# A change to a kernel

A Trainium2 kernel in Tile. Each change is traced through the code before it is run; then its result is given, and at the end why.

## The inputs

From the reference program:

~~~python
kernel_name = 'mk_gnn_preln_d1_gnn_r8_719f78'
~~~

The reference program's inputs, by name, type and shape:

~~~text
x: float32 [12500, 128]
src: int32 [212500]
dst: int32 [212500]
edge_attr_128: float32 [212500, 128]
edge_weight1: float32 [212500, 1]
L0_gnn_Wq: float32 [128, 128]
L0_gnn_bq: float32 [128]
L0_gnn_Wk: float32 [128, 128]
L0_gnn_bk: float32 [128]
L0_gnn_Wv: float32 [128, 128]
L0_gnn_bv: float32 [128]
L0_gnn_Wo: float32 [128, 128]
L0_gnn_bo: float32 [128]
L0_gnn_lam: float32 []
~~~

## The kernel

This version passes the check below. Parts that the changes do not touch are left out, as marked.

~~~python
from contextlib import ExitStack
import concourse.bass as bass
import concourse.tile as tile
from concourse import mybir
from concourse._compat import with_exitstack
F32 = mybir.dt.float32
BF = mybir.dt.bfloat16
I32 = mybir.dt.int32
AF = mybir.ActivationFunctionType
ALU = mybir.AluOpType
AX = mybir.AxisListType
PSUM = bass.MemoryType.PSUM
DRAM = bass.MemoryType.DRAM
HEADS = 8
DIM = 16
# ... lines 16 to 20 left out
def general_path(ctx: ExitStack, tc: tile.TileContext, x, src, dst, edge_attr,
                              edge_weight, Wq, bq, Wk, bk, Wv, bv, Wo, bo, lam, out):
    nc = tc.nc
    N, F = x.shape
    E = src.shape[0]
    P = 128
# ... lines 27 to 32 left out
    B = 4
# ... lines 34 to 52 left out
    nc.vector.tensor_scalar(ident_hi, ident, float(P), None, op0=ALU.mult)
# ... lines 54 to 57 left out
    slots = consts.tile([P, P], BF, name="slots")
    nc.gpsimd.iota(slots, pattern=[[1, P]], base=0, channel_multiplier=0,
                   allow_small_or_imprecise_dtypes=True)
# ... lines 61 to 72 left out
    for lo in range(0, NH, NPART):
# ... lines 74 to 87 left out
    with tc.tile_pool(name="wload", bufs=2) as wload, \
            tc.tile_pool(name="wps", bufs=2, space=PSUM) as wps:
# ... lines 90 to 105 left out
    with tc.tile_pool(name="prep", bufs=1) as prep:
# ... lines 107 to 120 left out
        nc.sync.dma_start(lam_sb, lam[None, :].to_broadcast([P, 1]))
        nc.gpsimd.tensor_tensor(att, weight, lam_sb.to_broadcast([P, J + 1]), op=ALU.pow)
# ... lines 123 to 135 left out
    with tc.tile_pool(name="node", bufs=2) as node, \
            tc.tile_pool(name="node_ps", bufs=2, space=PSUM) as node_ps, \
            tc.tile_pool(name="hist", bufs=4) as hist, \
            tc.tile_pool(name="hist_ps", bufs=1, space=PSUM) as hist_ps:
        for lo in range(0, NH, NPART):
# ... lines 141 to 173 left out
        nc.vector.tensor_tensor_scan(upto, degree, zeros, 0.0, op0=ALU.add, op1=ALU.add)
        before_ps = hist_ps.tile([P, 1], F32, name="before_ps")
        nc.tensor.matmul(before_ps, later, upto[:, NH - 1:NH], start=True, stop=True)
        before = hist.tile([P, 1], F32, name="before", bufs=1)
        nc.vector.tensor_copy(before, before_ps)
        nc.vector.tensor_scalar(end, upto, before, None, op0=ALU.add)
# ... lines 180 to 192 left out
    with tc.tile_pool(name="work", bufs=3) as work, \
            tc.tile_pool(name="tables", bufs=3) as tables, \
            tc.tile_pool(name="edge_ps", bufs=1, space=PSUM) as edge_ps:
        whole = edge_attr[:J * P, :].rearrange("(p j) f -> p j f", p=P)
        table = start
        for j, nb, p in groups:
            ea = work.tile([P, B, F], F32, name="ea", bufs=4)
# ... lines 200 to 203 left out
            qq = work.tile([P, B, 2, F], F32, name="qq", bufs=4)
# ... lines 205 to 209 left out
            oh_lo, oh_hi = one_hots(work, j, nb, p)
# ... lines 211 to 213 left out
            for b in range(nb):
# ... lines 215 to 217 left out
                nc.tensor.matmul(same_ps[:p, b, :p], lo_b[:p, j + b:j + b + 1].to_broadcast([p, p]),
                                 ident_b[:p, :p], start=True, stop=False)
                nc.tensor.matmul(same_ps[:p, b, :p], hi_b[:p, j + b:j + b + 1].to_broadcast([p, p]),
                                 ident_hi[:p, :p], start=False, stop=True)
            loT = work.tile([P, B, P], F32, name="loT", bufs=2)
# ... lines 223 to 225 left out
            at = work.tile([P, 2, B], F32, name="at")
            for b in range(nb):
# ... lines 228 to 230 left out
                same = work.tile([P, P], F32, name="same", bufs=2)
# ... lines 232 to 235 left out
            for b in range(nb):
                own = work.tile([P, NH], F32, name="own", bufs=2)
# ... lines 238 to 240 left out
            place = work.tile([P, B], I32, name="place")
            nc.vector.tensor_add(place[:p, :nb], at[:p, 0, :nb], at[:p, 1, :nb])
            row = to_rows(work, place[:p, :nb], [p, nb], "row")
            eT_ps = edge_ps.tile([P, B, P], F32, name="eT_ps", bufs=2)
            for b in range(nb):
                nc.tensor.transpose(eT_ps[:, b, :p], ea[:p, b, :], ident[:p, :p])
            eT = work.tile([P, B, P], F32, name="eT", bufs=2)
            nc.scalar.copy(eT[:, :nb, :p], eT_ps[:, :nb, :p])
            k_ps = edge_ps.tile([P, B, F], F32, name="k_ps", bufs=2)
            nc.tensor.matmul(k_ps[:p, :nb, :], ones[:, :p], bk_row[:, :nb, :], start=True, stop=False)
            for b in range(nb):
                nc.tensor.matmul(k_ps[:p, b, :], eT[:, b, :p], wk, start=False, stop=(b == nb - 1))
            prod = work.tile([P, B, 3, F], F32, name="prod", bufs=2)
            nc.vector.tensor_mul(prod[:p, :nb, 0:2, :], qq[:p, :nb, :, :],
                                 k_ps[:p, :nb, None, :].to_broadcast([p, nb, 2, F]))
            nc.vector.tensor_mul(prod[:p, :nb, 2, :], qq[:p, :nb, 0, :], qq[:p, :nb, 1, :])
            line = work.tile([P, B, R], F32, name="line")
            nc.vector.tensor_reduce(line[:p, :nb, :LOG],
                                    prod[:p, :nb].rearrange("p b i (h d) -> p b (i h) d", d=DIM),
                                    AX.X, ALU.add)
            nc.scalar.copy(line[:p, :nb, ATT], att[:p, j:j + nb])
            nc.scalar.copy(line[:p, :nb, DST:],
                           dst_f[:p, j:j + nb, None].to_broadcast([p, nb, R - DST]))
# ... lines 264 to 274 left out
    with tc.tile_pool(name="scan", bufs=2) as scan, \
            tc.tile_pool(name="scan_ps", bufs=2, space=PSUM) as scan_ps, \
            tc.tile_pool(name="back_ps", bufs=2, space=PSUM) as back_ps:
        last_d, last_m, last_den, last_num = None, None, None, None
        for s in range(NS):
            ls = scan.tile([P, 4, C, R], F32, name="ls", bufs=3)
            nc.sync.dma_start(ls.rearrange("p g c r -> p g (c r)"), lists[s])
            for c0 in range(0, C, NB):
# ... lines 283 to 285 left out
                for to, lo, n in ((logit, 0, R), (weight, ATT, 1), (node_id, DST, 1)):
                    nc.gpsimd.tensor_copy(
                        to.rearrange("p c (g r) -> p g c r", g=4),
                        ls[:, :, c0:c0 + NB, lo:lo + n].to_broadcast([P, 4, NB, R]))
# ... lines 290 to 310 left out
                nc.vector.tensor_tensor_scan(m[:, 1:], far, l_ps, m[:, 0:1], op0=ALU.add, op1=ALU.max)
                fall = scan.tile([P, W], F32, name="fall")
                nc.gpsimd.tensor_tensor(fall, m[:, :W], far, op=ALU.add)
# ... lines 314 to 323 left out
                nc.vector.tensor_tensor_scan(den, keep, e, 0.0 if last_den is None else last_den,
                                             op0=ALU.mult, op1=ALU.add)
                nc.vector.tensor_tensor_scan(num, keep, ew, 0.0 if last_num is None else last_num,
                                             op0=ALU.mult, op1=ALU.add)
# ... lines 328 to 338 left out
    with tc.tile_pool(name="ends", bufs=1) as ends, \
            tc.tile_pool(name="fin", bufs=2) as fin, \
            tc.tile_pool(name="fin_ps", bufs=2, space=PSUM) as fin_ps:
# ... lines 342 to 344 left out
        some = ends.tile([P, NH], F32, name="some")
        nc.vector.tensor_scalar(some, degree, 0.0, None, op0=ALU.is_gt)
        for g in range(4):
# ... lines 348 to 352 left out
            nc.vector.scalar_tensor_tensor(spot[:, g, :], e_g, -1.0, valid[:, g, :], op0=ALU.add,
                                           op1=ALU.mult)
        nc.vector.tensor_scalar(pen, valid, -1.0, FAR, op0=ALU.add, op1=ALU.mult)
        rows = to_rows(ends, spot, [P, 4, NH], "rows")
        for lo in range(0, NH, NFIN):
# ... lines 358 to 365 left out
            for g in range(4):
                m_g = st[:, :, g, 0:LOG]
                nc.vector.tensor_add(m_g, m_g,
                                     pen[:, g, part, None].to_broadcast([P, NFIN, LOG]))
# ... lines 370 to 391 left out
            nc.vector.tensor_mul(score, score,
                                 some[:, part, None].to_broadcast([P, NFIN, HEADS]))
            h = fin.tile([P, NFIN, F], F32, name="h")
            nc.vector.tensor_mul(h.rearrange("p n (h d) -> p (n h) d", d=DIM),
                                 v_sb[:, part, :].rearrange("p n (h d) -> p (n h) d", d=DIM),
                                 score.rearrange("p n h -> p (n h)")[:, :, None]
                                 .to_broadcast([P, NFIN * HEADS, DIM]))
# ... lines 399 to 420 left out
def ordered_path(ctx: ExitStack, tc: tile.TileContext, flag, x, src, dst, edge_attr, edge_weight,
                 Wq, bq, Wk, bk, Wv, bv, Wo, bo, lam, out):
    nc = tc.nc
    N, F = x.shape
    E = src.shape[0]
    P = 128
    NI = -(-N // P)
    NP = P * NI
    BE, JN = 512, 4
    NB = -(-E // BE)
    S = 5
    T = (NB + S - 1) // S
    G = T - 1
# ... lines 434 to 436 left out
    EL = E - (NB - 1) * BE
# ... lines 438 to 443 left out
    NU, CU = NI // 2, 7
# ... lines 445 to 454 left out
        of = parts_of(u)
# ... lines 456 to 473 left out
    nc.vector.tensor_reduce(third, threes, AX.X, ALU.add)
    before = consts.tile([P, 1], F32, name="before")
# ... lines 476 to 482 left out
    bv3, bk3, bo3 = [b3[:, i, None, :].to_broadcast([3, JN, F]) for i in range(3)]
# ... lines 484 to 504 left out
    def pin(inst):
        engine = str(inst.ins.engine)
        if engine in pinned:
            tc.add_manual_dep(inst.ins, pinned[engine], mybir.DependencyInfo(
                mybir.DependencyClass.NoSync, mybir.DependencyReason.DATA), reason="in order")
        pinned[engine] = inst.ins.name
        return inst
# ... lines 512 to 516 left out
    qqs, st, eas, behind, base_v = {}, {}, {}, {}, {}
    def block_rows(t):
        lo = t if t < G else t - 1
# ... lines 520 to 524 left out
        lo = t * BE
        of = bass.AP(far_d.tensor, far_d.offset + lo, [[G * BE, S], [0, H3], [1, BE + 1]])
# ... lines 527 to 531 left out
    def fetch_places(t, of=range(S)):
        if t >= G:
            return
        at, part = block_rows(t)
        if 0 in of:
            st[t]["relb"] = load.tile([K3, S, BE], BF, name="relb")
        for s in of:
            pin(nc.sync.dma_start(st[t]["relb"][:, s, :],
                                  rel_d[part].rearrange("(s b) e -> s b e", b=G)
                                  [None, s, at, :].to_broadcast([K3, BE])))
    def fetch_rows(t, of=range(S)):
# ... lines 543 to 555 left out
    def gather(g):
        if g < end:
# ... lines 558 to 567 left out
            qqs[g] = qq
# ... lines 569 to 591 left out
    with tc.tile_pool(name="prep", bufs=1) as prep, \
            tc.tile_pool(name="node", bufs=2) as node, \
            tc.tile_pool(name="prep_ps", bufs=2, space=PSUM) as prep_ps, \
            tc.tile_pool(name="node_ps", bufs=3, space=PSUM) as node_ps:
        lam_sb = prep.tile([RW, 1], F32, name="lam_sb")
        pin(nc.sync.dma_start(lam_sb, lam[None, :].to_broadcast([RW, 1])))
# ... lines 598 to 608 left out
        for lo, hi in zip(LOADS, LOADS[1:]):
            nodes_in(xq[:, 2 * lo:2 * hi, :], lo, hi - lo, nc.sync)
            if lo == 0:
                pin(nc.sync.dma_start(bq_all, bq[None, :].to_broadcast([P, F])))
# ... lines 613 to 639 left out
        with tc.If(lam_v != 0x3F800000):
            nc.gpsimd.tensor_tensor(weight, weight, lam_sb.to_broadcast([RW, RC]), op=ALU.pow)
# ... lines 642 to 650 left out
        def turn_edges(of, to, which=range(RB)):
# ... lines 652 to 662 left out
            return prep.tile([P, RC], BF, name="of", bufs=2)[:RW]
# ... lines 664 to 672 left out
        def edges_3():
# ... lines 674 to 677 left out
            for a in range(RB):
                part = rel[:, a * BE:(a + 1) * BE]
                pin(nc.vector.tensor_scalar(part, part, base_c[:, a:a + 1], 1.0, op0=ALU.subtract,
                                            op1=ALU.add))
# ... lines 682 to 688 left out
        def edges_5():
            bad = got["bad"] = prep.tile([RW, 1], F32, name="bad")
            pin(nc.vector.tensor_reduce(bad, got["step"][:, :RC], AX.X, ALU.min))
# ... lines 692 to 698 left out
        def biases():
            terms = prep.tile([1, 3, 3, F], BF, name="terms", tag="terms")
            rest = prep.tile([1, 3, F], F32, name="rest")
            pin(nc.vector.tensor_copy(terms[:, 0], b_row))
            pin(nc.vector.tensor_sub(rest, b_row, terms[:, 0]))
            pin(nc.vector.tensor_copy(terms[:, 1], rest))
            pin(nc.vector.tensor_sub(terms[:, 2], rest, terms[:, 1]))
            for i in range(3):
                pin(nc.sync.dma_start(b3[i:i + 1], terms[:, i]))
        def statistics(lo, hi):
# ... lines 709 to 713 left out
            total, apart, sq = sums3[:, 0], sums3[:, 1], sums3[:, 2]
            pin(nc.vector.tensor_add(total, stats[:, :, 1], stats[:, :, 4]))
            pin(nc.vector.tensor_sub(apart, stats[:, :, 1], stats[:, :, 4]))
            pin(nc.vector.tensor_add(sq, stats[:, :, 2], stats[:, :, 5]))
            pin(nc.vector.scalar_tensor_tensor(apart, apart, F / 4.0, apart, op0=ALU.mult,
                                               op1=ALU.mult))
            pin(nc.vector.tensor_add(sq, sq, apart))
# ... lines 721 to 742 left out
        def nodes_q(g):
            n = len(tiles_of(g))
            q_ps = node_ps.tile([P, JN, F], F32, name="q_ps")
            for b in range(n):
                pin(nc.tensor.matmul(q_ps[:, b, :], hTs[g][:, b, :], wq, start=(b == 0),
                                     stop=(b == n - 1)))
            q = xq[:, g * JN:g * JN + n, :]
            pin(nc.vector.tensor_add(q, q_ps[:, :n], bq_all[:, None, :].to_broadcast([P, n, F])))
            pin(nc.sync.dma_start(units(q_table, g * 2, n // 2, F),
                                  q.rearrange("p (u k) f -> p u (k f)", k=2)))
            del hTs[g]
        q3s = {}
        def terms_q(g):
# ... lines 756 to 762 left out
            if g > 0:
                n = len(tiles_of(g - 1))
                q = xq[:, (g - 1) * JN:(g - 1) * JN + n, :]
                q3 = q3s.pop(g - 1)
# ... lines 767 to 776 left out
        def measure(upto):
            while parts and parts[0][0] < (upto + 1) * JN:
                measured.append(statistics(*parts.pop(0)))
        def ready(upto):
            while measured and measured[0][0] < (upto + 1) * JN:
                scale(*measured.pop(0))
# ... lines 783 to 813 left out
        nc.vector.tensor_reduce(found[:, 0:1], bad_ps[:, :RW], AX.X, ALU.min)
# ... lines 815 to 822 left out
        nc.vector.tensor_reduce(found[:, 6:7], head_f[:, 1:].rearrange("o t s -> o (t s)"), AX.X, ALU.min)
        nc.vector.tensor_scalar(found[:, 6:7], found[:, 6:7], 0.5, None, op0=ALU.is_lt)
        nc.vector.tensor_sub(top_f, top_f, base_f)
        nc.vector.tensor_reduce(found[:, 1:2], top_f.rearrange("o t s -> o (t s)"), AX.X, ALU.max)
# ... lines 827 to 829 left out
        nc.vector.tensor_reduce(found[:, 2:3], halo[:, 1:S], AX.X, ALU.max)
        nc.vector.tensor_sub(halo[:, 0:S - 2], base_f[:, 1, 2:S], base_f[:, 0, 1:S - 1])
        nc.vector.tensor_scalar(halo[:, 0:S - 2], halo[:, 0:S - 2], float(W) - 0.5, None, op0=ALU.is_lt)
        nc.vector.tensor_reduce(found[:, 3:4], halo[:, 0:S - 2], AX.X, ALU.max)
        far = top_f
        nc.vector.tensor_sub(far, base_f, due)
        nc.vector.tensor_reduce(found[:, 4:5], far, AX.XY, ALU.min)
        nc.vector.tensor_scalar(found[:, 4:5], found[:, 4:5], -float(NEAR), None, op0=ALU.is_lt)
        nc.vector.tensor_reduce(found[:, 5:6], far[:, 0:2], AX.XY, ALU.max)
        nc.vector.tensor_scalar(found[:, 5:6], found[:, 5:6], float(NEAR), None, op0=ALU.is_gt)
        nc.vector.tensor_reduce(found[:, 7:8], found[:, 0:7], AX.X, ALU.max)
# ... lines 841 to 853 left out
        pin(nc.vector.tensor_scalar(den, den, 1e-30, None, op0=ALU.max))
        pin(nc.vector.reciprocal(den, den))
        pin(nc.vector.tensor_mul(num, num, den))
        pin(nc.vector.tensor_add(score, num[:, :, 0:HEADS], num[:, :, HEADS:2 * HEADS]))
        pin(nc.vector.tensor_add(score, score, num[:, :, 2 * HEADS:]))
    class Nodes:
        def __init__(self, of):
            self.of = of
            self.n = 2 * len(of)
            self.h = self.hT = None
        def load_x(self, to=None):
            self.x = fin.tile([P, JN, F], F32, name="x_in", bufs=5) if to is None else to
            for i, u in enumerate(self.of):
                unit_in(self.x[:, 2 * i:2 * i + 2, :], u)
        def load_sums(self, to=None, more=None):
            self.ab = fin.tile([P, JN, 2, 2 * H3], F32, name="ab", bufs=3) if to is None else to
            for i, u in enumerate(self.of):
                both = slice(2 * i, 2 * i + 2)
                of = parts_of(u)
                def rows(s):
                    return (sums[s][u * UN:(u + 1) * UN].rearrange("(p k) i c -> p k (i c)", p=P))
                pin(nc.sync.dma_start(self.ab[:, both].rearrange("p k i c -> p k (i c)"), rows(of[0])))
                if len(of) > 1:
                    pin(nc.scalar.dma_start(more[:, both].rearrange("p k i c -> p k (i c)"), rows(of[1])))
        def normalize(self, lo, hi):
            if lo == 0 and self.h is None:
                self.h = fin.tile([P, JN, F], F32, name="h", bufs=4)
            for b in range(lo, min(hi, self.n)):
                n = 2 * self.of[b // 2] + b % 2
                pin(nc.scalar.activation(self.h[:, b, :], self.x[:, b, :], AF.Relu,
                                         bias=shift[:, n:n + 1], scale=inv[:, n:n + 1]))
        def scores(self):
            n = self.n
            score = self.score = fin.tile([P, JN, HEADS], F32, name="score")
            scores_of(self.ab[:, :n], score[:, :n])
        def turn(self, to):
            for b in range(self.n):
                pin(nc.tensor.transpose(to[:, b, :], self.h[:, b, :], ident))
            if self.hT is None:
                self.hT = fin.tile([P, JN, P], F32, name="hT")
            pin(nc.scalar.copy(self.hT[:, :self.n], to[:, :self.n]))
        def product(self, to, bias, w):
            pin(nc.tensor.matmul(to[:, :self.n, :], ones3, bias[:, :self.n, :], start=True, stop=False))
            for b in range(self.n):
                pin(nc.tensor.matmul(to[:, b, :], self.hT[:, b, :], w, start=False,
                                     stop=(b == self.n - 1)))
        def project_v(self, to):
            self.held = to
            self.product(to, bv3, wv)
        def weigh(self, to):
            pin(nc.vector.tensor_mul(
                self.h[:, :self.n, :].rearrange("p n (h d) -> p (n h) d", d=DIM),
                to[:, :self.n, :].rearrange("p n (h d) -> p (n h) d", d=DIM),
                self.score[:, :self.n, :].rearrange("p n h -> p (n h)")[:, :, None]
                .to_broadcast([P, self.n * HEADS, DIM])))
        def project_o(self, to):
            n = self.n
            self.product(to, bo3, wo)
            o = self.h[:, :n]
            self.held = to
            pin(nc.scalar.activation(o, to[:, :n], AF.Copy, scale=SLOPE))
        def add_x(self, engine):
            n, to = self.n, self.held
            o, y = self.h[:, :n], self.x[:, :n]
            pin(nc.vector.tensor_max(o, o, to[:, :n]))
            pin(engine.tensor_add(y, o, y))
        def store(self):
            for i, u in enumerate(self.of):
                y = self.x[:, 2 * i:2 * i + 2, :].rearrange("p k f -> p (k f)")
                if u < NU - 1:
                    pin(nc.sync.dma_start(units(out, u, 1, F)[:, 0, :], y))
                else:
                    pin(nc.sync.dma_start(out[u * UN:, :].rearrange("(p k) f -> p (k f)", k=2),
                                          y[:LAST, :]))
    pairs, todo = {}, sorted((stored_at(u), u) for u in range(NU) if stored_at(u) is not None)
    for t in range(0, T - 1, 2):
        if len(todo) > 1 and todo[1][0] <= t:
            pairs[t] = Nodes([todo.pop(0)[1], todo.pop(0)[1]])
    rest = [u for _, u in todo] + [u for u in range(NU) if stored_at(u) is None]
    rest = [Nodes(rest[i:i + 2]) for i in range(0, len(rest), 2)]
# ... lines 934 to 940 stand in the diff
                d = st[g // S]["relb"][:, g % S, :]
                pin(nc.scalar.activation(d, d, AF.Abs, bias=before[:K3]))
                pin(nc.scalar.activation(oh, d, AF.Relu, bias=1.0, scale=-1.0))
        def turn(g):
            eT_ps = ps.tile([P, JN, P], F32, name="eT_ps", bufs=1)
            for j in range(JN):
                pin(nc.tensor.transpose(eT_ps[:, j, :], eas[g // S][:, g % S, j * F:(j + 1) * F], ident))
            eT = work.tile([P, JN, P], F32, name="eT", bufs=3)
# ... lines 949 to 955 stand in the diff
                                     stop=(j == JN - 1)))
# ... lines 957 to 963 stand in the diff
            qds[g] = work.tile([P, JN, F], F32, name="qd")
            pin(nc.scalar.copy(qds[g], qd_ps))
            del ohs[g]
        def logits(g):
# ... lines 968 to 981 stand in the diff
            ends_t.append(scan.tile([K4, P], BF, name=f"ends_t{i + 2}", bufs=1))
            nc.vector.memset(ends_t[-1][0:1, :], 1.0)
        def small(shape, name):
            return ps.tile(shape, F32, name=name, tag="small", bufs=3)
        l_end = scan.tile([R, HEAD], F32, name="l_end", bufs=1)
        nc.vector.memset(l_end, 0.0)
        def turn_logits(t):
            l_ps = small([R, P, JN], "l_ps")
            for j in range(JN):
                pin(nc.tensor.transpose(l_ps[:, :, j], lTs[t][:, j].rearrange("p s c -> p (s c)"),
                                        ident))
            st[t]["l"] = l_ps.rearrange("r p j -> r (p j)")
            if t == 0:
                l_few = scan.tile([R, HEAD], F32, name="l_few", bufs=1)
                pin(nc.scalar.copy(l_few, st[t]["l"][:, :HEAD]))
                pin(nc.sync.dma_start(l_end[:R - H3, :], l_few[H3:, :]))
        def logits_few():
            eT_ps = small([P, EL], "few_ps")
            pin(nc.tensor.transpose(eT_ps, few["ea"], ident[:EL, :EL]))
            eT = scan.tile([P, EL], F32, name="few_eT", bufs=1)
            pin(nc.scalar.copy(eT, eT_ps))
            k_ps = small([EL, F], "few_ps")
            pin(nc.tensor.matmul(k_ps, ones3[:, :EL], b3[:, 1, :], start=True, stop=False))
            pin(nc.tensor.matmul(k_ps, eT, wk, start=False, stop=True))
            prod = scan.tile([EL, 3, F], F32, name="few_prod", bufs=1)
            for i in range(2):
                pin(nc.vector.tensor_mul(prod[:, 2 * i, :], few["q"][:, i, :], k_ps))
            pin(nc.vector.tensor_mul(prod[:, 1, :], few["q"][:, 0, :], few["q"][:, 1, :]))
            l = scan.tile([EL, H3], F32, name="few_l", bufs=1)
            pin(nc.vector.tensor_reduce(l, prod.rearrange("p i (h d) -> p (i h) d", d=DIM), AX.X,
                                        ALU.add))
            l_ps = small([H3, EL], "few_ps")
            pin(nc.tensor.transpose(l_ps, l, ident[:EL, :EL]))
            lT = scan.tile([H3, EL], F32, name="few_lT", bufs=1)
            pin(nc.scalar.copy(lT, l_ps))
            pin(nc.sync.dma_start(l_end[R - H3:, :EL], lT))
        def scan_on(t):
            d = st[t]
            n = BE if t < G else HEAD
            u = d["u"] = scan.tile([R, BE], F32, name="u", bufs=3)
            pin(nc.vector.tensor_tensor_scan(u[:, :n], d["far"][:, :n], d["l"] if t < G else l_end,
                                             last.get("u", -FAR), op0=ALU.add, op1=ALU.max))
            last["u"] = u[:, BE - 1:]
            if t > 0:
                head = st[t - 1]["head"] = scan.tile([R, HEAD], F32, name="head")
                pin(nc.vector.tensor_tensor_scan(head[:, ::-1], d["far"][:, HEAD:0:-1],
                                                 u[:, HEAD - 1::-1], -FAR, op0=ALU.add, op1=ALU.max))
        def scan_back(t):
            d = st[t]
            if t < G:
                m = d["m"] = scan.tile([R, BE], F32, name="m")
                pin(nc.vector.tensor_tensor_scan(m[:, ::-1], d["far"][:, BE:0:-1], d["u"][:, ::-1],
                                                 d["head"][:, 0:1], op0=ALU.add, op1=ALU.max))
            else:
                head = st[t - 1]["head"]
                m = d["m"] = scan.tile([R, HEAD], F32, name="m_end", bufs=1)
                pin(nc.vector.tensor_sub(m, head, l_end))
        def turn_max(t):
            d = st[t]
            n, width = (P, BE) if t < G else (HEAD // JN, HEAD)
            m_ps = d["mT"] = small([P, JN, R], "m_ps")
            for j in range(JN):
                pin(nc.tensor.transpose(m_ps[:n, j, :], d["m"][:, j:width:JN], ident[:R, :R]))
        def powers(t):
            d = st[t]
            back = d["back"] = work.tile([P, JN, S, 2, H3], F32, name="back")
            mT = d["mT"].rearrange("p j (s c) -> p j s c", s=S)
            if t < G:
                e = back[:, :, :, 0, :]
                pin(nc.vector.tensor_sub(e, lTs[t], mT))
                pin(nc.scalar.activation(e, e, AF.Exp, scale=SCALE))
                del lTs[t]
            else:
                n = HEAD // JN
                pin(nc.scalar.activation(back[:n, :, :, 0, :], mT[:n], AF.Exp, scale=-SCALE))
        def weigh_powers(t):
            at, part = block_rows(t)
            att = att_t[:, part, :].rearrange("p (s b) j -> p j s b", b=G)[:, :, :, at:at + 1]
            back = st[t]["back"]
            n = P if t < G else HEAD // JN
            pin(nc.vector.tensor_mul(back[:n, :, :, 1, :], back[:n, :, :, 0, :],
                                     att[:n].to_broadcast([n, JN, S, H3])))
# ... lines 1064 to 1068 left out
        def show_ends(t):
            sel = st[t]["sel"] = work.tile([P, JN, S, W], F32, name="sel", bufs=3)
# ... lines 1071 to 1077 left out
        trios = [(0, (0, 1, 2)), (S - 3, (1, 2))]
        def to_rows(t):
            d = st[t]
            n = P if t < G else HEAD // JN
            w_ps = small([3 * W, 2, 3, 2 * H3], "w_ps")
            for i, (lo, _) in enumerate(trios):
                for j in range(JN):
                    pin(nc.tensor.matmul(w_ps[:, i].rearrange("p s c -> p (s c)"),
                                         d["sel"][:n, j, lo:lo + 3, :].rearrange("p s w -> p (s w)"),
                                         d["back"][:n, j, lo:lo + 3].rearrange("p s i c -> p (s i c)"),
                                         start=(i == 0 and j == 0), stop=(i == 1 and j == JN - 1)))
            rows = work.tile([3 * W, 2, 3, 2 * H3], F32, name="rows")
            pin(nc.scalar.copy(rows, w_ps))
            d["rows"] = rows
        def put_rows(t, of=range(S)):
            for i, (lo, own) in enumerate(trios):
                for k in own:
                    s = lo + k
                    if s not in of:
                        continue
                    first = 1 if t == 0 and s > 0 else 0
                    upto = 1 if t == T - 1 and s < S - 1 else W
                    pin(nc.sync.dma_start(
                        sums[s][first:NP][bass.ds(base_v[t][s], upto - first), t % 2, :],
                        st[t]["rows"][k * W + first:k * W + upto, i, k, :]))
            if S - 1 in of:
                del st[t], base_v[t]
        def later(f, t, *more):
            if 0 <= t < T:
                f(t, *more)
        def nodes_before(t, s):
            new, old = pairs.get(t - t % 2), pairs.get(t - t % 2 - 2)
            if new and t % 2 == 1 and s == 4:
                new.project_v(small([P, JN, F], "node_ps"))
            if old and t % 2 == 0 and s == 4:
                old.project_o(small([P, JN, F], "node_ps"))
        def nodes_between(t, s):
            new, old = pairs.get(t - t % 2), pairs.get(t - t % 2 - 2)
            even = t % 2 == 0
            if new and even and s == 0:
                new.load_x()
            if new and even and s == 2:
                new.normalize(0, 2)
            if new and even and s == 3:
                new.load_sums()
                new.normalize(2, 4)
            if new and not even and s == 0:
                new.scores()
            if new and not even and s == 1:
                new.turn(small([P, JN, P], "node_ps"))
            if new and not even and s == 4:
                new.weigh(new.held)
            if old and even and s == (1 if t < T else 2):
                old.turn(small([P, JN, P], "node_ps"))
            if old and even and s == 4:
                old.add_x(nc.vector)
            if old and not even and s == 0:
                old.store()
        starts = (0, 1, 3, 4, 6)
        assert len(rest) <= len(starts)
        late, turned = {}, {2: (0, 1), 5: (2, 3), 7: (4,)}
        def halves(n=2):
            return [gath.tile([P, JN, F], F32, name="qq") for _ in range(n)]
        def begin_rest(at):
            if at in turned:
                late.update(zip(turned[at], halves(len(turned[at]))))
            for r, (of, begin) in enumerate(zip(rest, starts)):
                if at == begin:
                    to, of.h = halves()
                    of.load_x(to)
                if at == begin + 2:
                    of.normalize(0, 4)
                if at == begin + 3:
                    of.hT = late[r]
                    of.turn(small([P, JN, P], "node_ps"))
            if at == LOOK - 1:
                for of in rest:
                    of.more = None
                    if any(len(parts_of(u)) > 1 for u in of.of):
                        more = gath.tile([P, JN, F], F32, name="qq").rearrange("p j f -> p (j f)")
# ... lines 1158 to 1166 stand in the diff
        fetch_places(1)
        fetch_rows(1)
        one_hots(0)
        turn(0)
        spread_q(0)
        project(0)
        turn(1)
        one_hots(1)
        one_hots(2)
        for g in range(end):
            s, t = g % S, g // S
            nodes_before(t, s)
            gather(g + LOOK)
            if s == 0:
                fetch_edges(t + 1)
            if g + 1 < end:
                spread_q(g + 1)
                behind[g + 1, 0] = pinned[products]
                project(g + 1)
                behind[g + 1, 1] = pinned[products]
            if g + 2 < end:
                turn(g + 2)
                behind[g + 1, 2] = pinned[products]
            logits(g)
            one_hots(g + 3)
            if s == 0:
                if t > 0:
                    turn_logits(t - 1)
                    scan_on(t - 1)
                later(select, t - 2)
            elif s == 1:
                later(scan_back, t - 2)
                if t == 1:
                    logits_few()
            elif s == 2:
                later(turn_max, t - 2)
                later(powers, t - 2)
            elif s == 3:
                later(show_ends, t - 2)
                later(weigh_powers, t - 2)
                fetch(t + 2)
            else:
                later(to_rows, t - 2)
            ahead, k = (t + 2, s - 3) if s > 2 else (t + 1, s + 2)
            if ahead > 1:
                fetch_rows(ahead, [k])
                fetch_places(ahead, [k])
            later(put_rows, t - 2 if s == 4 else t - 3, [(s + 1) % S])
            if t == G - 1:
                if 0 < s < 4:
                    select(G - 3 + s)
                elif s == 4:
                    for i in (G - 2, G - 1, G):
                        show_ends(i)
            behind[g + 1, 3] = pinned[products]
            nodes_between(t, s)
            begin_rest(g - (end - LOOK))
            if g < S:
                of = [u for u in range(NU) if g in parts_of(u)]
                pin(nc.scalar.dma_start(
                    sums[g][of[0] * UN:(of[0] + len(of)) * UN].rearrange(
                        "(n p) i c -> p n (i c)", p=P),
                    blank[:, None, :].to_broadcast([P, 2 * len(of), 2 * 2 * H3])))
        leaving, last_pair = pairs[G - 3], pairs[G - 1]
        leaving.store()
        put_rows(G - 3, range(1, S))
        turn_logits(G - 1)
# ... lines 1234 to 1241 stand in the diff
        scan_back(G - 1)
        turn_max(G - 1)
        scan_back(G)
        turn_max(G)
        for t in (G - 2, G - 1, G):
            powers(t)
        for t in (G - 2, G - 1, G):
            weigh_powers(t)
        last_pair.weigh(last_pair.held)
        for t in (G - 2, G - 1, G):
            to_rows(t)
# ... lines 1253 to 1260 stand in the diff
        last_pair.store()
        ab = ends_ab[:, :sum(of.n for of in rest)]
        for r, of in enumerate(rest):
            if of.more is not None:
                some = ends_ab[:, r * JN:r * JN + of.n]
                pin(nc.vector.tensor_add(some, some, of.more))
        score = scan.tile([P, len(rest) * JN, HEADS], F32, name="end_score", bufs=1)
        scores_of(ab, score[:, :ab.shape[1]])
        for r, of in enumerate(rest):
            of.score = score[:, r * JN:(r + 1) * JN]
        for r in range(len(rest) + 2):
            if r < len(rest):
                rest[r].weigh(rest[r].held)
            if 0 <= r - 1 < len(rest):
                rest[r - 1].turn(small([P, JN, P], "node_ps"))
            if 0 <= r - 2:
                rest[r - 2].project_o(small([P, JN, F], "node_ps"))
                rest[r - 2].add_x(nc.vector)
                rest[r - 2].store()
@with_exitstack
def kernel_body(ctx: ExitStack, tc: tile.TileContext, x, src, dst, edge_attr,
                              edge_weight, Wq, bq, Wk, bk, Wv, bv, Wo, bo, lam, out):
    nc = tc.nc
    given = (x, src, dst, edge_attr, edge_weight, Wq, bq, Wk, bk, Wv, bv, Wo, bo, lam, out)
    flags = ctx.enter_context(tc.tile_pool(name="flags", bufs=1))
    flag = flags.tile([1, 1], I32, name="flag")
    ordered_path(tc, flag, *given)
    other = nc.values_load(flag[0:1, 0:1], min_val=0, max_val=1)
    with tc.If(other != 0):
        general_path(tc, *given)
_INS = ['x', 'src', 'dst', 'edge_attr_128', 'edge_weight1', 'L0_gnn_Wq', 'L0_gnn_bq', 'L0_gnn_Wk',
        'L0_gnn_bk', 'L0_gnn_Wv', 'L0_gnn_bv', 'L0_gnn_Wo', 'L0_gnn_bo', 'L0_gnn_lam']
_OUTS = [((12500, 128), 'float32')]
def kernel(**inputs):
    import numpy as _np
    import concourse.bacc as _bacc
    import concourse.tile as _tile
    from concourse import mybir as _mybir
    from concourse.bass_utils import run_bass_kernel_spmd as _run
    nc = _bacc.Bacc("TRN2", target_bir_lowering=False, num_devices=1)
    arrays, args = {}, []
    for name in _INS:
        a = _np.ascontiguousarray(inputs[name])
        arrays[f"in_{name}_dram"] = a
        args.append(nc.dram_tensor(f"in_{name}_dram", a.shape, _mybir.dt.from_np(a.dtype), kind="ExternalInput").ap())
    for i, (shape, dtype) in enumerate(_OUTS):
        dt = _mybir.dt.from_np(_np.dtype(dtype))
        args.append(nc.dram_tensor(f"out_{i}_dram", shape, dt, kind="ExternalOutput").ap())
    with _tile.TileContext(nc) as tc:
        kernel_body(tc, *args)
    r = _run(nc, [arrays], core_ids=[0])
    got = tuple(r.results[0][f"out_{i}_dram"] for i in range(len(_OUTS)))
    return got[0]
~~~

## The check

Each version is built for the chip and then run in the instruction-level simulator with its race detector on. The run must end, and the outputs must be finite and agree with the reference within bounds. A version can fail by a data race, a semaphore race, a deadlock, NaN or inf, wrong values, a read of memory that it has not written, or a refusal by the build. The simulator fills memory that was never written with NaN and refuses most reads of bytes that still belong to an earlier tile. Tile gives a tile its slot at its first write; tiles of one tag take their slots in the order in which the code first writes them, while other ready work may be reordered; a deadlock over slots is found when the kernel is built. The race detector takes semaphore waits and drains, with what follows from them, as order. Queue order serves between TensorE's matmuls and transposes, except in the row-tile case below; on another engine it does not order a compute instruction's write after an earlier compute instruction's read, whatever the distance. It also counts as data races, when nothing orders them, two engines on one PSUM bank and 32-partition quadrant, reads included; two matmuls from different row tiles of one tiling mode into one bank and quadrant; and two Pool instructions in which different Q7 cores both read or both write the same 16 partitions, the cores being counted from each operand's start partition. A wait on an engine's compute instruction covers its earlier compute instructions. Most reads of SBUF or PSUM bytes last written under another tensor's name are refused, padding included.

## Change 1, to the kernel above

~~~diff
--- before.py
+++ after.py
@@ -934,7 +934,11 @@
     with tc.tile_pool(name="work", bufs=2) as work, \
             tc.tile_pool(name="scan", bufs=2) as scan, \
             tc.tile_pool(name="ps", bufs=1, space=PSUM) as ps:
-        ks, eTs, qds, q_ps, ohs, lTs = {}, {}, {}, {}, {}, {}
+        kqs, eTs, qds, ohs, lTs, prods = {}, {}, {}, {}, {}, {}
+        def bank(g, i):
+            if g not in kqs:
+                kqs[g] = ps.tile([P, 2, JN, F], F32, name="kq_ps", bufs=2)
+            return kqs[g][:, i]
         def one_hots(g):
             if g < end:
                 oh = ohs[g] = work.tile([K3, BE], BF, name="oh", bufs=5)
@@ -949,7 +953,7 @@
             pin(nc.scalar.copy(eT, eT_ps))
             eTs[g] = eT
         def project(g):
-            k_ps = ks[g] = ps.tile([P, JN, F], F32, name="k_ps", bufs=2)
+            k_ps = bank(g, 0)
             pin(nc.tensor.matmul(k_ps, ones3, bk3, start=True, stop=False))
             for j in range(JN):
                 pin(nc.tensor.matmul(k_ps[:, j, :], eTs[g][:, j, :], wk, start=False,
@@ -957,7 +961,7 @@
             del eTs[g]
         def spread_q(g):
             s, d = g % S, st[g // S]
-            qd_ps = q_ps[g] = ps.tile([P, JN, F], F32, name="qd_ps", bufs=2)
+            qd_ps = bank(g, 1)
             for j in range(JN):
                 pin(nc.tensor.matmul(qd_ps[:, j, :], ohs[g][:, j * P:(j + 1) * P],
                                      d["win"][:, s, :], start=(j == 0), stop=(j == JN - 1)))
@@ -968,14 +972,20 @@
             s, t = g % S, g // S
             if s == 0:
                 lTs[t] = scan.tile([P, JN, S, H3], F32, name="lT", bufs=4)
-            prod = work.tile([P, JN, 3, F], F32, name="prod")
-            pin(nc.vector.tensor_mul(prod[:, :, 2, :], qds[g], ks[g]))
-            pin(nc.vector.tensor_mul(prod[:, :, 1, :], qqs[g], q_ps[g]))
-            pin(nc.vector.tensor_mul(prod[:, :, 0, :], qqs[g], ks[g]))
-            pin(nc.vector.tensor_reduce(lTs[t][:, :, s, :],
-                                        prod.rearrange("p j i (h d) -> p j (i h) d", d=DIM), AX.X,
-                                        ALU.add))
-            del ks[g], qds[g], q_ps[g], qqs[g]
+            if s % 2 == 0:
+                prods[0] = work.tile([P, JN, 2, 3, F], F32, name="prod", bufs=1)
+            prod = prods[0][:, :, s % 2]
+            pin(nc.vector.tensor_mul(prod[:, :, 2, :], qds[g], kqs[g][:, 0]))
+            pin(nc.vector.tensor_mul(prod[:, :, 0:2, :],
+                                     qqs[g][:, :, None, :].to_broadcast([P, JN, 2, F]),
+                                     kqs[g].rearrange("p i j f -> p j i f")))
+            if s % 2 == 1 or s == S - 1:
+                lo = s - s % 2
+                pin(nc.vector.tensor_reduce(
+                    lTs[t][:, :, lo:s + 1, :].rearrange("p j s c -> p j (s c)"),
+                    prods[0][:, :, :s + 1 - lo].rearrange("p j s i (h d) -> p j (s i h) d", d=DIM),
+                    AX.X, ALU.add))
+            del kqs[g], qds[g], qqs[g]
         last = {}
         ends_ab = scan.tile([P, len(rest) * JN, 2, 2 * H3], F32, name="ends_ab", bufs=1)
         for i in range(2):
@@ -1158,9 +1168,16 @@
                         of.more = more[:, :of.n * 4 * H3].rearrange(
                             "p (k i c) -> p k i c", k=of.n, i=2)
                         pin(nc.gpsimd.memset(of.more, 0.0))
-        def hold(of, name):
-            of.held = ps.tile([P, JN, F], F32, name=name, bufs=1 if name == "eT_ps" else 2)
+        banks = []
+        def hold(of, apart=False):
+            if apart:
+                of.held = ps.tile([P, JN, F], F32, name="eT_ps", bufs=1)
+            else:
+                of.held = banks.pop(0)
             of.product(of.held, bv3, wv)
+        def more_banks():
+            both = ps.tile([P, 2, JN, F], F32, name="kq_ps", bufs=2)
+            banks.extend([both[:, 0], both[:, 1]])
         products = str(mybir.EngineType.PE)
         fetch_rows(0)
         fetch(1)
@@ -1234,8 +1251,9 @@
         last_pair.scores()
         last_pair.turn(small([P, JN, P], "node_ps"))
         scan_on(G - 1)
-        hold(rest[0], "eT_ps")
-        last_pair.project_v(ps.tile([P, JN, F], F32, name="k_ps", bufs=2))
+        hold(rest[0], True)
+        more_banks()
+        last_pair.project_v(banks.pop(0))
         scan_back(G - 2)
         turn_max(G - 2)
         scan_on(G)
@@ -1253,8 +1271,12 @@
             put_rows(t)
         for r, of in enumerate(rest):
             of.load_sums(ends_ab[:, r * JN:r * JN + of.n], of.more)
-        for r, name in ((1, "k_ps"), (2, "qd_ps"), (3, "qd_ps"), (4, "k_ps")):
-            hold(rest[r], name)
+        hold(rest[1])
+        more_banks()
+        for r in (2, 3):
+            hold(rest[r])
+        banks.append(last_pair.held)
+        hold(rest[4])
         last_pair.turn(small([P, JN, P], "node_ps"))
         last_pair.project_o(small([P, JN, F], "node_ps"))
         last_pair.add_x(nc.vector)
~~~

### Trace

1. The hunks, in order.
 - Hunk 1: the dicts `ks` and `q_ps` become `kqs`, and `prods` is new. `bank(g, i)` makes one PSUM tile `[P, 2, JN, F]`, tag `kq_ps`, bufs=2.
 - Hunks 2 and 3: `project` writes half 0 and `spread_q` writes half 1.
 - Hunk 4: `logits` uses `prod` `[P, JN, 2, 3, F]`, bufs=1, shared by two groups. Two multiplies merge into one, and the reduce runs at s = 1, 3, 4.
 - Hunk 5: `hold` takes a half from the list `banks`, and `more_banks` adds a tile.
 - Hunk 6: `rest[0]` keeps `eT_ps`; `last_pair` takes the first half.
 - Hunk 7: `rest[1]` to `rest[4]` take halves, the last one being `last_pair.held`.

2. PSUM space. JN=4 and F=128 (the matmul `hTs[g][:, b, :]` contracts over P, and `edge_attr_128` and the output width 128 agree). A half is 4·128·4 = 2048 B, exactly one bank; a tile is two banks, and two buffers are four. `eT_ps` has one and `small` three, so 8 in all. Before, `k_ps` and `qd_ps` had 2+2 with the same 1+3, also 8. No printed line adds another tag to `ps`. The sum closes at the limit, with no bank over it.

3. Do the matmuls stay in one bank? `k_ps = bank(g, 0)` covers bytes 0 to 2047 of the tile and `bank(g, 1)` bytes 2048 to 4095. The Trainium skill's PSUM page says that a matmul targets one bank and that `first_mm` clears that bank's bits only. `start=(j == 0)` in `spread_q` therefore clears the second bank alone, and `start=True` in `project` the first alone. The two accumulation groups do not disturb one another. Closed.

4. Slots of `kq_ps`. Before the loop, `spread_q(0)` creates and first writes tile 0; `project(0)` finds it in `kqs`. In trip g=0, `spread_q(1)` takes the second slot, `project(1)` fills it, and `logits(0)` reads tile 0. In trip g=1, `spread_q(2)` needs tile 0's slot, which is released by the ACT copy to `qds[0]` and by `logits(0)`, all issued earlier. A middle trip is the same. In the last trip `if g + 1 < end` is false and `logits(end-1)` reads what trip end-2 wrote. The queue orders contain no cycle: PE waits for a DVE instruction whose inputs are tiles already issued on PE.

5. Can PE and DVE, or ACT and DVE, meet in a bank? PE's `project(g+1)` works in the other tile while `logits(g)` reads tile g. Within one tile, ACT reads bank 1 in `nc.scalar.copy(qds[g], qd_ps)`, and DVE reads bank 1 in the merged multiply. The first DVE multiply reads `qds[g]`, so it waits for that copy, and the merged multiply comes behind it by `pin`. PE may write bank 0 (`project`) while ACT copies bank 1: different banks. Closed by the `qds[g]` operand and the bank split.

6. Is the merged multiply legal and right? Inputs are `qqs[g]` broadcast to `[P, 4, 2, 128]` in SBUF and `kqs[g]` permuted to p j i f, with steps 128, 512, 1. There is only one PSUM tensor input, which the PSUM page requires of VectorE. One VectorE read covers two banks; the advanced-details page says that trn2 allows reading several PSUM banks in one instruction. The output `prod[:, :, 0:2, :]` has steps 768, 128, 1. Three free dims match `tensor_mul(prod[:p, :nb, 0:2, :], ...)` of the general path, which builds. Values: i=0 gives qq·k and i=1 gives qq·qd, as the old lines put into 0 and 1; index 2 stays qd·k.

7. The shared `prod`. At s=0 a tile is made and half 0 filled; at s=1 half 1 is filled and the reduce has lo=0, reading `:2`; at s=2 there is a new tile, at s=3 lo=2; at s=4 a new tile, only half 0 is filled, `s == S - 1` fires with lo=4 and reads `:1`. The unwritten half is not read. The input view merges s (step 384), i (128) and h (16): 2·3·8 = 48 groups of 16, in order s, i, h. The output merges s (step H3=24) and c: 48 elements contiguous, j step 120. Shapes agree, for n=1 also (24). The 48 outputs land as (s, i·8+h), the old layout.

8. Does bufs=1 on `prod` risk a race or a block? The tile of s=2 first writes after the reduce of s=1 reads, both on DVE. Queue order would not serve for that, but the slot's release depends on all accessors of the old tile, so Tile orders the write after it with a wait. The reduce is earlier in `pin` order, so no cycle arises. SBUF: 4·2·3·128·4 = 12288 B once, against 6144 B twice. No growth.

9. Do readers of `lTs[t]` see complete data? `turn_logits(t - 1)` runs at s=0 of block t, after the s=4 reduce of block t-1. For the last block `turn_logits(G - 1)` follows the loop. `powers` is later still. All five columns are written by the s=1, s=3 and s=4 reduces.

10. The tail. `more_banks()` makes tile A, `last_pair.project_v(banks.pop(0))` writes A0 and sets `held` to it. A's slot was tile end-2's, already consumed. Then `hold(rest[1])` pops A1. The second `more_banks()` makes B; `rest[2]` and `rest[3]` pop B0 and B1. The list is then empty, `banks.append(last_pair.held)` adds A0, and `rest[4]` pops it. Would the pops run dry? Five pops against four halves plus one: no.

11. Is A0 still needed when `rest[4]` overwrites it? `last_pair.weigh(last_pair.held)` is printed before the `to_rows` loop, so the DVE read precedes the write in program order, and Tile puts a wait on the PE write of the same tile. `last_pair.project_o(small(...))` replaces `held` only afterwards, so the append takes A0 and not a `small` tile. While PE writes A1 or B, DVE may read A0: other banks.

12. Are A and B live together, and is every hold read whole? The tag has two buffers and no third tile is made after B, so neither is evicted. `product` writes `to[:, :self.n, :]` with a start over the bank, and `weigh` reads the same `:self.n`. `both[:, 0]` is a `[P, JN, F]` view, which `to[:, b, :]` and the rearrange accept. A unit with n=2 reads nothing unwritten.

13. Leftover names. The printed lines no longer use the dicts `ks` or `q_ps`. Lines 1064 to 1068 and 1071 to 1077 are left out; nothing printed suggests they use them.

14. Weighing. No fault was found. The riskiest new access is `rest[4]`'s product into A0, closed by the earlier `last_pair.weigh(last_pair.held)` in the same tile; next is the two-bank read in `logits`, closed by the single PSUM operand and the `qds[g]` dependency. The forecast is that the version passes, with some doubt left for the exactly full PSUM made of two-bank tiles.

Verdict before the run: it passes the check (chance of passing: 88 in 100).

### Result

The version passed the check.

## Why change 1 passed

A near version deadlocked:

~~~text
DeadlockException: Deadlock detected!
Tile kq_ps_24202 (needed by I-24203, InstMatmult from kernel.py::896) is waiting for a slot of tag 'kq_ps' (without tag= or offset=, a tile's tag is its name) of pool 'ps' (bufs=2); all of that tag's slots are held by kq_ps_24079, kq_ps_24191.
If the tiles on a line above must be live at the same time, raise bufs= for their tag or give some of them another tag.
  line 1331, in kernel: with _tile.TileContext(nc) as tc:
~~~

From that version to this one:

~~~diff
--- before.py
+++ after.py
@@ -1276,5 +1276,5 @@
         for r in (2, 3):
             hold(rest[r])
-        more_banks()
+        banks.append(last_pair.held)
         hold(rest[4])
         last_pair.turn(small([P, JN, P], "node_ps"))
~~~

The place most easily broken is the tail, where five value products need a bank of `kq_ps`: `last_pair` and `rest[1]` to `rest[4]`. Tag `kq_ps` has two slots of two halves. The first tile, A, holds `last_pair` and `rest[1]`; the second, B, holds `rest[2]` and `rest[3]`. The passing version gives `rest[4]` no new tile: `banks.append(last_pair.held)` hands it A's first half. The read there, `last_pair.weigh(last_pair.held)`, is written before the holds of `rest[1]` to `rest[4]`, so Tile can make the matmul wait for it, and nothing in that wait depends on the later matmul.

The near version called `more_banks()` at that point. Its message names `kq_ps_24202` waiting for a slot while `kq_ps_24079` and `kq_ps_24191` hold both, likely A and B. A needs `rest[1].weigh` to be released and B needs those of `rest[2]` and `rest[3]`, all in the final loop. `pin` puts those DVE multiplies behind `last_pair.add_x(nc.vector)`, which needs `last_pair.project_o`, pinned on PE behind the product of `rest[4]`. The cycle follows from the code; the message gives the two full slots. A finished half does not free a tile's slot.

The trace in hindsight. Steps 10 to 12 decided it: five pops against four halves plus one reused half, the read of A0 written before `rest[4]` overwrites it, and "no third tile is made after B". Recounted: PSUM 4+1+3 = 8 banks, 48 reduce outputs per j, `prod` 12288 B against two of 6144 B. Step 12 speaks only of eviction; the near run shows that a third tile deadlocks instead. Steps 2 and 13 leave open what unprinted lines add to `ps` or use of the old names; the pass settles both for the build and the simulator. On a chip: not run.

To carry over. When several PSUM tiles become halves of one larger tile, check that each new tile's slot can be released by readers that do not wait, through pinned engine order, on the write needing that slot. A half already read can be rewritten in place while the other half is still live.
